# A change to a kernel

A Trainium2 kernel in raw Bass. Each change is traced through the code before it is run; then its result is given, and at the end why.

## The inputs

From the reference program:

~~~python
kernel_name = 'mk_adaln_ffn_d2_seqx_r4_e41d29'
~~~

The reference program's inputs, by name, type and shape:

~~~text
x: float32 [128, 64, 1024]
cond_512: float32 [128, 128]
L0_cond_weights: float32 [4, 64, 64, 3]
L0_cond_biases: float32 [4, 64]
L0_cond_mod_w: float32 [4, 64, 128]
L0_cond_mod_b: float32 [4, 64]
L0_ffn_A: float32 [4, 16, 1024]
L0_ffn_B: float32 [4, 1024, 16]
L0_ffn_Wr: float32 [4, 1024]
L1_cond_weights: float32 [4, 64, 64, 3]
L1_cond_biases: float32 [4, 64]
L1_cond_mod_w: float32 [4, 64, 128]
L1_cond_mod_b: float32 [4, 64]
L1_ffn_base_W: float32 [1024, 1024]
L1_ffn_router_W: float32 [8, 1024]
L1_ffn_lora_A: float32 [8, 1024, 16]
L1_ffn_lora_B: float32 [8, 16, 1024]
~~~

## The kernel

This version passes the check below. Parts that the changes do not touch are left out, as marked.

~~~python
from contextlib import ExitStack
import concourse.bass as bass
from concourse import mybir
F32 = mybir.dt.float32
F32R = mybir.dt.float32r
ALU = mybir.AluOpType
ACT = mybir.ActivationFunctionType
AX_X = mybir.AxisListType.X
P = 128
HALF = 64
PAD_LOGIT = -3.0e38
def build(nc, x, cond_t, conv_t, conv_b, mod_t, mod_b, ffn0_t, lora_b0, ffn1_t, lora_b1, experts, out):
    B, C, L = x.shape
    K = conv_t.shape[3]
    NL = conv_b.shape[2]
    (E0, E1), R = experts, lora_b0.shape[0] // experts[0]
    NPAIR = B // 2
    H = L // 2
    SCALE = 1.0 / float((C * K ** 2) ** 0.5)
    EPS = 1e-8
    N0 = E0 * R
    N1 = E1 * R
    PROJ0 = N0 + E0
    MIDS1 = N1 + E1
    WC = L + MIDS1
    KT = L // P
    IB = KT // 2
# ... lines 28 to 32 left out
    with ExitStack() as ctx:
        def sb(name, shape, dt=F32):
            return ctx.enter_context(nc.sbuf_tensor(name, shape, dt))
        def psum(name, shape):
            return ctx.enter_context(nc.psum_tensor(name, shape, F32))
        def sem(name):
            return ctx.enter_context(nc.semaphore(name))
        def sem_gs(name):
            return [[sem(f"{name}_g{g}_s{s}") for s in range(2)] for g in range(2)]
        def sem_gsl(name, layers):
            return [[[sem(f"{name}_g{g}_s{s}_l{l}") for l in range(layers)] for s in range(2)] for g in range(2)]
        TILES = {0: 0, 1: 2, 3: 6}
        NT = 10
        cw = [sb(f"conv_w_{h}", [P, 2, NT, P], F32R) for h in ("hi", "lo")]
        R2 = sb("layer2_w", [P, 2, 2, P])
        CV = sb("tiles_value", [P, 3 * 2 * P])
        CT = [sb(f"tiles_{h}", [P, 3 * 2 * P], F32R) for h in ("hi", "lo")]
# ... lines 50 to 56 left out
        PS = [sb(f"p_shifted_{h}", [P, 2, H + 2], F32R) for h in ("hi", "lo")]
        P3_ODD = H + 3
        P3 = [sb(f"p3_{h}", [P, 2, 2 * P3_ODD], F32R) for h in ("hi", "lo")]
        V = sb("layer_value", [P, 2, 2, H + 1])
        Y = sb("conv_out", [P, 2, H])
        yT = [sb(f"y_t_{h}", [P, KT, P], F32R) for h in ("hi", "lo")]
        XN = sb("x_rows_sb", [P, L])
        X1 = sb("x1_rows", [P, L])
        NTAB = 10
# ... lines 66 to 72 left out
        G = [sb("gated0_twice", [P, 2, N0]), sb("gated1", [P, 1, N1])]
        GT = [[sb(f"gated{g}_t_{h}", [P, P], F32R) for h in ("hi", "lo")] for g in range(2)]
# ... lines 75 to 81 left out
        gate_e = sb("gate_exp", [P, 2, 8])
# ... lines 83 to 91 left out
        SM_MIDS = (0, 136)
        SM_GT = 0
        SM_END = 416
# ... lines 95 to 117 left out
        value_done = sem_gsl("value_done", 3)
# ... lines 119 to 138 left out
        gated_done = [sem(f"gated_done_g{g}") for g in range(2)]
# ... lines 140 to 153 left out
        FL = 2 * NL
# ... lines 155 to 170 left out
        UP = {(-1, 0): (0, 1, 3), (0, 0): (3, 3, 1), (1, 0): (1, 0, 0),
              (-1, 1): (0, 0, 1), (0, 1): (1, 3, 3), (1, 1): (3, 1, 0)}
        UP_KEYS = list(UP)
        DOWN = {-2: (1, 0, 0), -1: (3, 1, 0), 0: (3, 3, 1), 1: (1, 3, 3), 2: (0, 1, 3), 3: (0, 0, 1)}
        DOWN_KEYS = list(DOWN)
        def fixed_quads():
            a = {(0, 0): None, (1, 0): 0, (0, 1): 0, (1, 1): 1}
            b = {(0, 0): 1, (1, 0): 2, (0, 1): 2, (1, 1): None}
            return [a, b]
        def adjoint_quads():
            res = []
            for top in (-1, 1):
                for j in (-1, 0):
                    res.append({(kh, mh): UP_KEYS.index((top - mh - j, kh)) if abs(top - mh - j) <= 1 else None
                                for kh in range(2) for mh in range(2)})
            return res
        def layer2_quads():
            a = {(0, 0): 0, (1, 0): 1, (0, 1): None, (1, 1): 0}
            b = {(0, 0): 2, (1, 0): None, (0, 1): 1, (1, 1): 2}
            return [a, b]
        def down_quads():
            res = []
            for j in range(4):
                d = {}
                for kh in range(2):
                    for mh in range(2):
                        pos = 2 * (j - 1) + (1 - kh)
                        h = pos - 2 * (1 - mh)
                        d[(kh, mh)] = DOWN_KEYS.index(h) if h in DOWN else None
                res.append(d)
            return res
        def n_of(g, it):
            return it + 1 if g == 0 else it
        def wait(eng, s, count):
            if isinstance(count, int) and count <= 0:
                return
            eng.wait_ge(s, count)
        def groups(it):
            if isinstance(it, int) and it == 0:
                return (0,)
            if isinstance(it, int) and it >= NPAIR:
                return (1,) if it == NPAIR else ()
            return (0, 1)
        def iterations(eng, body):
            body(0)
            body(1)
            with eng.Fori(2, NPAIR - 1) as it:
                body(it)
            body(NPAIR - 1)
            body(NPAIR)
        VALUE_N = (1, 6, 1)
        AFTER_BANK0, AFTER_ENDS = 5, 3
        LO_N = (1, 3)
        GATE_STEPS = (10, 13)
        N_PADS = 16
        def p3_top(h, s):
            return P3[h][0:C, s, 0:2 * (P3_ODD - 1)].rearrange("p (v m) -> p v m", v=2)[:, :, 0:H + 1]
        def p3_bottom(h, s, v):
            a = (P3_ODD, 0)[v]
            return P3[h][C:P, s, a:a + H]
# ... lines 231 to 245 left out
        WIDE = 3 + KT + 2
        EARLY = 8
        block = ctx.enter_context(nc.Block())
        @block.sync
        def _(sp):
# ... lines 251 to 259 left out
            def load_wide(j):
                _, buf, src = wide_part(j, 0)
                if j >= 2:
                    sp.wait_ge(su_wl, j - 1)
                sp.dma_start(buf, src).then_inc(ld_wide[j % 2], 16)
# ... lines 265 to 267 left out
            def load_doubled(it):
                if 0 not in groups(it):
                    return
                for s in range(2):
                    if isinstance(it, int) and it == 1:
                        sp.wait_ge(p0_ready[0][s], 1)
                    else:
                        wait(sp, p0_ready[1][s], it - 1)
                    src = x_rows[bass.ds(it * P + s * C, C), :]
                    sp.dma_start(X2[0:C, s, 1:L + 1], src).then_inc(x2_loaded[s], 16)
                    sp.dma_start(X2[C:P, s, 0:L], src).then_inc(x2_loaded[s], 16)
            def load_rows(it):
                if 0 not in groups(it):
                    return
                wait(sp, x1_kept, it * 32)
                sp.dma_start(XN[:, :], x_rows[bass.ds(it * P, P), :]).then_inc(xn_loaded, 16)
            load_doubled(0)
# ... lines 285 to 288 left out
            def body(it):
                load_doubled(it + 1)
                if 0 in groups(it):
                    if 0 in groups(it + 1):
                        for s in range(2):
                            sp.wait_ge(p0_ready[0][s], it + 2)
                    for b in range(2):
                        sp.wait_ge(x1_done[b], it + 1)
                    for s in range(2):
                        src = XN[s * C:(s + 1) * C, :]
                        sp.dma_start(X2[0:C, s, 1:L + 1], src).then_inc(x1_doubled[s], 16)
                        sp.dma_start(X2[C:P, s, 0:L], src).then_inc(x1_doubled[s], 16)
                if 1 in groups(it):
                    sp.wait_ge(out_done, it)
                    sp.dma_start(out_rows[bass.ds((it - 1) * P, P), :], Yf).then_inc(out_stored, 16)
                if 0 in groups(it):
                    for s in range(2):
                        rows = slice(s * C, (s + 1) * C)
                        sp.dma_start(X1[rows, :], XN[rows, :]).then_inc(x1_kept, 16)
                    for s in range(2):
                        sp.wait_ge(x1_doubled[s], (it + 1) * 32)
                    load_rows(it + 1)
# ... lines 311 to 313 left out
        def _(pool):
            nc.gpsimd.memset(ident[:, :], 0.0).then_inc(pool_step, 1)
            pool.wait_ge(pool_step, 1)
            nc.gpsimd.affine_select(out=ident[:, :], in_=ident[:, :], compare_op=ALU.not_equal, fill=1.0,
                                    base=0, pattern=[[-1, P]], channel_multiplier=1).then_inc(ident_done, 1)
            pads = [(P1[h][:, :, c:c + 1].bitcast(F32), 0.0) for h in range(2) for c in (0, H + 1)]
            pads += [(PS[h][rows, :, c:c + 1].bitcast(F32), 0.0) for h in range(2)
                     for rows, c in ((slice(0, C), H), (slice(C, P), 0))]
            pads += [(P3[h][:, :, c:c + 1].bitcast(F32), 0.0) for h in range(2) for c in (H, P3_ODD - 1)]
            pads += [(top_in[0][:, :], PAD_LOGIT), (top_two[0][:, :], PAD_LOGIT),
                     (top_in[1][:, :], -1.0), (top_two[1][:, :], -1.0)]
            assert len(pads) == N_PADS
            for n, (ap, value) in enumerate(pads):
                nc.gpsimd.memset(ap, value).then_inc(pads_done, 1)
                pool.wait_ge(pads_done, n + 1)
            pool.wait_ge(setup_done, 1)
            for s in range(2):
                nc.gpsimd.memset(X2[0:C, s, 0:1], 0.0).then_inc(pool_step, 1)
                pool.wait_ge(pool_step, 2 + 2 * s)
                nc.gpsimd.memset(X2[C:P, s, L:L + 1], 0.0).then_inc(pool_step, 1)
                pool.wait_ge(pool_step, 3 + 2 * s)
            def split(g, s, n):
                src = X2[:, s, 0:L + 1:2]
                style = pool_stage[:, g, s:s + 1].broadcast_to([P, H + 1])
                hi = P0[g][0][:, s, 0:H + 1]
                nc.gpsimd.tensor_tensor(hi, src, style, ALU.mult).then_inc(p0_part[g][s], 1)
                pool.wait_ge(p0_part[g][s], n * 2 - 1)
                nc.gpsimd.tensor_tensor(src, src, style, ALU.mult).then_inc(p0_part[g][s], 1)
                pool.wait_ge(p0_part[g][s], n * 2)
                nc.gpsimd.tensor_tensor(P0[g][1][:, s, 0:H + 1], src, hi.bitcast(F32), ALU.subtract
                                        ).then_inc(p0_ready[g][s], 1)
            def stage(g, pair, count):
                nc.gpsimd.tensor_copy(pool_stage[:, g, :], tab[:, g, T_S0, bass.ds(pair * 2, 2)]
                                      ).then_inc(pstage_done[g], 1)
                pool.wait_ge(pstage_done[g], count)
            def split0(it):
                stage(0, it, it + 1)
                for s in range(2):
                    pool.wait_ge(x2_loaded[s], (it + 1) * 32)
                    wait(pool, conv_done[0][s][0], it)
                    split(0, s, it + 1)
            def split1(it):
                stage(1, it - 1, it)
                for s in range(2):
                    pool.wait_ge(x1_doubled[s], it * 32)
                    wait(pool, conv_done[1][s][0], it - 1)
                    split(1, s, it)
            split0(0)
            split0(1)
            split1(1)
            with pool.Fori(2, NPAIR) as it:
                split0(it)
                split1(it)
            split1(NPAIR)
        @block.scalar
        def _(act):
            act.wait_ge(su_v, 1)
            nc.scalar.activation(dem, dem, ACT.Sqrt).then_inc(su_q, 1)
            def wide_hi(j):
                dst, src, _ = wide_part(j, 0)
                act.wait_ge(ld_wide[j % 2], 16 * (j // 2 + 1))
                nc.scalar.copy(dst, src).then_inc(su_wh, 1)
            for j in range(EARLY):
                wide_hi(j)
            act.wait_ge(setup_done, 1)
            def stage(g, it):
                if g not in groups(it):
                    return
                pair = it if g == 0 else it - 1
                for s in range(2):
                    wait(act, value_done[g][s][2], n_of(g, it) - 1)
                nc.scalar.copy(act_stage[:, g, :, :], tab[:, g, :, bass.ds(pair * 2, 2)]).then_inc(stage_done[g], 1)
                act.wait_ge(stage_done[g], n_of(g, it))
            def value0(g, s, it):
                if g not in groups(it):
                    return
                act.wait_ge(conv_done[g][s][0], n_of(g, it))
                if g == 1 and 0 in groups(it):
                    act.wait_ge(lo_done[0][s][1], (it + 1) * LO_N[1])
                if g == 0:
                    wait(act, lo_done[1][s][1], (it - 1) * LO_N[1])
                scale, bias = (act_stage[:, g, t, s:s + 1] for t in (T_SC0, T_B0))
                nc.scalar.activation(V[:, s, 0, 0:H], ring[:, s, 0, :], ACT.Identity, bias=bias, scale=scale
                                     ).then_inc(value_done[g][s][0], 1)
            def shift_hi(g, s, it):
                if g not in groups(it):
                    return
                act.wait_ge(hi_done[g][s][0], n_of(g, it))
                nc.scalar.copy(PS[0][0:C, s, 0:H], P1[0][C:P, s, 1:H + 1].bitcast(F32)).then_inc(shifted_hi[g][s], 1)
                nc.scalar.copy(PS[0][C:P, s, 1:H + 1], P1[0][0:C, s, 1:H + 1].bitcast(F32)
                               ).then_inc(shifted_hi[g][s], 1)
            def value12(g, s, it):
                if g not in groups(it):
                    return
                act.wait_ge(conv_done[g][s][1], n_of(g, it))
                def scaled(dst, src, bias, rows):
                    nc.scalar.activation(dst, src, ACT.Identity, bias=act_stage[rows, g, bias, s:s + 1],
                                         scale=act_stage[rows, g, T_SC2, s:s + 1]).then_inc(value_done[g][s][1], 1)
                every, top, bottom = slice(0, P), slice(0, C), slice(C, P)
                scaled(V[:, s, 1, 1:H], ring[:, s, 0, 1:H], T_BI, every)
                scaled(V[bottom, s, 1, 0:1], small[bottom, SM_END:SM_END + 1], T_AB, bottom)
                scaled(V[top, s, 1, H:H + 1], small[top, SM_END + 1:SM_END + 2], T_AB, top)
                scaled(V[:, s, 0, 1:H - 1], ring[:, s, 1, 1:H - 1], T_BI, every)
                scaled(V[:, s, 0, 0:1], ring[:, s, 1, 0:1], T_C0, every)
                scaled(V[:, s, 0, H - 1:H], ring[:, s, 1, H - 1:H], T_C1, every)
            def y2_hi_top(g, s, it):
                if g not in groups(it):
                    return
                act.wait_ge(value_done[g][s][1], n_of(g, it) * VALUE_N[1])
                nc.scalar.copy(p3_top(0, s), V[0:C, s, :, :]).then_inc(hi_done[g][s][1], 1)
            def value3(g, s, it):
                if g not in groups(it):
                    return
                act.wait_ge(conv_done[g][s][2], n_of(g, it))
                if g == 0 or (isinstance(it, int) and it == NPAIR):
                    wait(act, out_stored, (it - 1) * 16)
                nc.scalar.activation(Y[:, s, :], ring[:, s, 1, :], ACT.Identity, bias=bias_nat[:, g, 3:4],
                                     scale=act_stage[:, g, T_SC3, s:s + 1]).then_inc(value_done[g][s][2], 1)
            def r2_hi(g, it):
                if g not in groups(it):
                    return
                act.wait_ge(scaled_done[g], n_of(g, it))
                for s in range(2):
                    if g == 1 and 0 in groups(it):
                        act.wait_ge(conv_done[0][s][1], it + 1)
                    if g == 0:
                        wait(act, conv_done[1][s][1], it - 1)
                nc.scalar.copy(CT[0][:, 0:4 * P], CV[:, 0:4 * P]).then_inc(scaled_hi[g], 1)
            def part_a(g, it):
                if g not in groups(it):
                    return
                act.wait_ge(part_psum[g][0], n_of(g, it))
                nc.scalar.copy(CV[:, 0:4 * P], main[:, 0, :]).then_inc(part_copied[g], 1)
                nc.scalar.copy(CV[:, 4 * P:6 * P].rearrange("p (s n) -> p s n", s=2)[:, :, 0:C],
                               main[:, 0, 0:2 * P].rearrange("p (s n) -> p s n", s=2)[:, :, 0:C]
                               ).then_inc(part_copied[g], 1)
            def tiles_hi(g, it):
                if g not in groups(it):
                    return
                act.wait_ge(tile_summed[g], n_of(g, it) * 2)
                act.wait_ge(part_copied[g], n_of(g, it) * 2)
                nc.scalar.copy(CT[0][:, :], CV[:, :]).then_inc(tile_hi[g], 1)
            def turned_hi(g, s, it):
                if g not in groups(it):
                    return
                act.wait_ge(yt_psum[g][s], n_of(g, it))
                nc.scalar.copy(yT[0][:, :, s * C:(s + 1) * C], tr[:, :, :].rearrange("p b (h c) -> p (b h) c", h=2)
                               ).then_inc(yt_hi[g][s], 1)
            def mids_second(g, it):
                if g not in groups(it):
                    return
                n = (PROJ0, MIDS1)[g]
                act.wait_ge(mids_done[g], n_of(g, it))
                if g == 1 and 0 in groups(it):
                    act.wait_ge(gated_done[0], (it + 1) * 2)
                col = SM_MIDS[g] + n
                nc.scalar.copy(mids_lo[:, 0:n], small[:, col:col + n]).then_inc(mids_lo_copied[g], 1)
            def gate_exp(g, it):
                if g not in groups(it):
                    return
                act.wait_ge(negmax_done[g], n_of(g, it))
                nm, ne = ((N0, E0), (N1, E1))[g]
                nc.scalar.activation(gate_e[:, g, 0:ne], mids[:, nm:nm + ne], ACT.Exp, bias=neg_max[:, g:g + 1]
                                     ).then_inc(exp_done[g], 1)
            def gated_hi(g, it):
                if g not in groups(it):
                    return
                act.wait_ge(gt_psum[g], n_of(g, it))
                nc.scalar.copy(GT[g][0][:, :], small[:, SM_GT:SM_GT + P]).then_inc(gt_hi[g], 1)
            stage(0, 0)
            r2_hi(0, 0)
            part_a(0, 0)
            tiles_hi(0, 0)
            for s in range(2):
                value0(0, s, 0)
                shift_hi(0, s, 0)
            def body(it):
                stage(1, it)
                value12(0, 0, it)
                y2_hi_top(0, 0, it)
                value12(0, 1, it)
                r2_hi(1, it)
                y2_hi_top(0, 1, it)
                value0(1, 0, it)
                value0(1, 1, it)
                shift_hi(1, 0, it)
                value3(0, 0, it)
                part_a(1, it)
                shift_hi(1, 1, it)
                tiles_hi(1, it)
                value3(0, 1, it)
                stage(0, it + 1)
                if isinstance(it, int) and it == 0:
                    for j in range(EARLY, WIDE):
                        wide_hi(j)
                value12(1, 0, it)
                turned_hi(0, 0, it)
                y2_hi_top(1, 0, it)
                value12(1, 1, it)
                r2_hi(0, it + 1)
                turned_hi(0, 1, it)
                y2_hi_top(1, 1, it)
                value3(1, 0, it)
                mids_second(0, it)
                gate_exp(0, it)
                part_a(0, it + 1)
                value3(1, 1, it)
                gated_hi(0, it)
                turned_hi(1, 0, it)
                tiles_hi(0, it + 1)
                value0(0, 0, it + 1)
                turned_hi(1, 1, it)
                shift_hi(0, 0, it + 1)
                value0(0, 1, it + 1)
                shift_hi(0, 1, it + 1)
                mids_second(1, it)
                gate_exp(1, it)
                gated_hi(1, it)
            iterations(act, body)
        @block.vector
        def _(dve):
            chain = [0]
            def link(ins):
                chain[0] += 1
                ins.then_inc(dve_step, 1)
                dve.wait_ge(dve_step, chain[0])
            dve.wait_ge(ld_small, 16 * 9)
            link(nc.vector.tensor_tensor(squares, Vf[:, 0:FL * K * C], Vf[:, 0:FL * K * C], ALU.mult))
            for d in range(2):
                nc.vector.tensor_reduce(w2t[:, :, d, :], squares.rearrange("p (n k c) -> p n c k", n=FL, k=K), AX_X,
                                        ALU.add).then_inc(su_w2, 1)
# ... lines 545 to 577 left out
            def settle(steps):
                chain[0] += steps
                dve.wait_ge(dve_step, chain[0])
            def wide_lo(j):
                dve.wait_ge(su_wh, j + 1)
                hi, src, _ = wide_part(j, 0)
                nc.vector.tensor_tensor(wide_part(j, 1)[0], src, hi.bitcast(F32), ALU.subtract).then_inc(su_wl, 1)
# ... lines 585 to 650 left out
            nc.vector.memset(top_q[:, :], 0.0).then_inc(setup_done, 1)
            def split0(g, s, it):
                if g not in groups(it):
                    return
                n = n_of(g, it)
                value, hi, lo = V[:, s, 0, 0:H], P1[0][:, s, 1:H + 1], P1[1][:, s, 1:H + 1]
                dve.wait_ge(value_done[g][s][0], n)
                nc.vector.tensor_copy(hi, value).then_inc(hi_done[g][s][0], 1)
                dve.wait_ge(hi_done[g][s][0], n)
                nc.vector.tensor_tensor(lo, value, hi.bitcast(F32), ALU.subtract).then_inc(lo_done[g][s][0], 1)
            def shift_lo(g, s, it):
                if g not in groups(it):
                    return
                dve.wait_ge(lo_done[g][s][0], n_of(g, it))
                nc.vector.tensor_copy(PS[1][0:C, s, 0:H], P1[1][C:P, s, 1:H + 1].bitcast(F32)
                                      ).then_inc(shifted_lo[g][s], 1)
                nc.vector.tensor_copy(PS[1][C:P, s, 1:H + 1], P1[1][0:C, s, 1:H + 1].bitcast(F32)
                                      ).then_inc(shifted_lo[g][s], 1)
            def split12(g, s, it):
                if g not in groups(it):
                    return
                n = n_of(g, it)
                dve.wait_ge(value_done[g][s][1], n * VALUE_N[1])
                for v in range(2):
                    nc.vector.tensor_copy(p3_bottom(0, s, v), V[C:P, s, v, 0:H]).then_inc(hi_bottom_done[g][s], 1)
                for v in range(2):
                    dve.wait_ge(hi_bottom_done[g][s], n * 2 - 1 + v)
                    nc.vector.tensor_tensor(p3_bottom(1, s, v), V[C:P, s, v, 0:H], p3_bottom(0, s, v).bitcast(F32),
                                            ALU.subtract).then_inc(lo_done[g][s][1], 1)
                dve.wait_ge(hi_done[g][s][1], n)
                nc.vector.tensor_tensor(p3_top(1, s), V[0:C, s, :, :], p3_top(0, s).bitcast(F32), ALU.subtract
                                        ).then_inc(lo_done[g][s][1], 1)
            def scale_r2(g, it):
                if g not in groups(it):
                    return
                dve.wait_ge(stage_done[g], n_of(g, it))
                if g == 1 and 0 in groups(it):
                    dve.wait_ge(tile_lo[0], it + 1)
                if g == 0:
                    wait(dve, tile_lo[1], it - 1)
                nc.vector.tensor_tensor(CV[:, 0:4 * P].rearrange("p (k s n) -> p k s n", k=2, s=2),
                                        R2[:, g, :, None, :].broadcast_to([P, 2, 2, P]),
                                        act_stage[:, g, T_SC1, None, :, None].broadcast_to([P, 2, 2, P]), ALU.mult
                                        ).then_inc(scaled_done[g], 1)
            def r2_lo(g, it):
                if g not in groups(it):
                    return
                dve.wait_ge(scaled_hi[g], n_of(g, it))
                nc.vector.tensor_tensor(CT[1][:, 0:4 * P], CV[:, 0:4 * P], CT[0][:, 0:4 * P].bitcast(F32),
                                        ALU.subtract).then_inc(scaled_lo[g], 1)
            def sum_tiles(g, it):
                if g not in groups(it):
                    return
                dve.wait_ge(part_psum[g][1], n_of(g, it))
                dve.wait_ge(part_copied[g], n_of(g, it) * 2)
                nc.vector.tensor_tensor(CV[:, 0:4 * P], CV[:, 0:4 * P], main[:, 1, :], ALU.add
                                        ).then_inc(tile_summed[g], 1)
                nc.vector.tensor_copy(CV[:, 4 * P:6 * P].rearrange("p (s n) -> p s n", s=2)[:, :, C:P],
                                      main[:, 1, 2 * P:4 * P].rearrange("p (s n) -> p s n", s=2)[:, :, C:P]
                                      ).then_inc(tile_summed[g], 1)
            def tiles_lo(g, it):
                if g not in groups(it):
                    return
                dve.wait_ge(tile_hi[g], n_of(g, it))
                nc.vector.tensor_tensor(CT[1][:, :], CV[:, :], CT[0][:, :].bitcast(F32), ALU.subtract
                                        ).then_inc(tile_lo[g], 1)
            def turned_lo(g, s, it):
                if g not in groups(it):
                    return
                dve.wait_ge(yt_hi[g][s], n_of(g, it))
                cols = slice(s * C, (s + 1) * C)
                nc.vector.tensor_tensor(yT[1][:, :, cols], tr[:, :, :].rearrange("p b (h c) -> p (b h) c", h=2),
                                        yT[0][:, :, cols].bitcast(F32), ALU.subtract).then_inc(yt_lo[g][s], 1)
            def gating(g, it):
                if g not in groups(it):
                    return
                n = n_of(g, it)
                count = [0]
                def step(ins):
                    count[0] += 1
                    ins.then_inc(gate_step[g], 1)
                    dve.wait_ge(gate_step[g], (n - 1) * GATE_STEPS[g] + count[0])
                def settle():
                    nc.vector.memset(wait_taker[:, :], 0.0)
                dve.wait_ge(mids_lo_copied[g], n)
                col = SM_MIDS[g]
                ne = (E0, E1)[g]
                nm = (N0, N1)[g]
                step(nc.vector.tensor_tensor(mids[:, 0:nm + ne], small[:, col:col + nm + ne], mids_lo[:, 0:nm + ne],
                                             ALU.add))
                logits = mids[:, nm:nm + ne]
                e = gate_e[:, g, 0:ne]
                if g == 0:
                    step(nc.vector.tensor_copy(top_in[0][:, 0:ne], logits))
                    settle()
                    step(nc.vector.max(top_max[:, :], top_in[0][:, :]))
                    nc.vector.tensor_scalar(neg_max[:, 0:1], top_max[:, 0:1], -1.0, None, ALU.mult
                                            ).then_inc(negmax_done[0], 1)
                else:
                    step(nc.vector.tensor_reduce(top_max[:, 0:1], logits, AX_X, ALU.max))
                    nc.vector.tensor_scalar(neg_max[:, 1:2], top_max[:, 0:1], -1.0, None, ALU.mult
                                            ).then_inc(negmax_done[1], 1)
                    dve.wait_ge(exp_done[1], n)
                    step(nc.vector.tensor_reduce(gate_s[:, 1:2], e, AX_X, ALU.add))
                    step(nc.vector.reciprocal(gate_r[:, 1:2], gate_s[:, 1:2]))
                    step(nc.vector.tensor_scalar(top_in[1][:, 0:ne], e, gate_r[:, 1:2], None, ALU.mult))
                    settle()
                    step(nc.vector.max(top_max[:, :], top_in[1][:, :]))
                step(nc.vector.tensor_copy(top_two[g][:, 0:2], top_max[:, 0:2]))
                settle()
                step(nc.vector.match_replace(out=top_q[:, :], in_to_replace=top_two[g][:, :],
                                             in_values=top_in[g][:, :], imm_value=3.0e38))
                step(nc.vector.tensor_tensor(gate_m[:, 0:ne], top_q[:, 0:ne], top_in[g][:, 0:ne], ALU.not_equal))
                if g == 0:
                    dve.wait_ge(exp_done[0], n)
                    step(nc.vector.tensor_tensor(gate[:, 0:ne], gate_m[:, 0:ne], e, ALU.mult))
                else:
                    step(nc.vector.tensor_tensor(gate[:, 0:ne], gate_m[:, 0:ne], top_in[1][:, 0:ne], ALU.mult))
                step(nc.vector.tensor_reduce(gate_s[:, g:g + 1], gate[:, 0:ne], AX_X, ALU.add))
                step(nc.vector.reciprocal(gate_r[:, g:g + 1], gate_s[:, g:g + 1]))
                step(nc.vector.tensor_scalar(gate[:, 0:ne], gate[:, 0:ne], gate_r[:, g:g + 1],
                                             (LORA0_SCALE, LORA1_SCALE)[g], ALU.mult, ALU.mult))
                for d in range(2 - g):
                    nc.vector.tensor_tensor(G[g][:, d, :].rearrange("p (e r) -> p e r", e=ne),
                                            mids[:, 0:nm].rearrange("p (e r) -> p e r", e=ne),
                                            gate[:, 0:ne, None].broadcast_to([P, ne, R]), ALU.mult
                                            ).then_inc(gated_done[g], 1)
                assert count[0] == GATE_STEPS[g]
            def gated_lo(g, it):
                if g not in groups(it):
                    return
                dve.wait_ge(gt_hi[g], n_of(g, it))
                nc.vector.tensor_tensor(GT[g][1][:, :], small[:, SM_GT:SM_GT + P], GT[g][0][:, :].bitcast(F32),
                                        ALU.subtract).then_inc(gt_lo[g], 1)
            def add_out(it):
                if 1 not in groups(it):
                    return
                dve.wait_ge(ffn_done[1], it)
                dve.wait_ge(x1_kept, it * 32)
                nc.vector.tensor_tensor(Y[:, :, :], X1[:, :].rearrange("p (b n) -> p b n", b=2), main[:, :, :],
                                        ALU.add).then_inc(out_done, 1)
            def add_x1(it):
                if 0 not in groups(it):
                    return
                dve.wait_ge(ffn_done[0], it + 1)
                dve.wait_ge(xn_loaded, (it + 1) * 16)
                for b in range(2):
                    cols = slice(b * H, (b + 1) * H)
                    nc.vector.tensor_tensor(XN[:, cols], XN[:, cols], ring[:, b, 1, :], ALU.add
                                            ).then_inc(x1_done[b], 1)
            scale_r2(0, 0)
            r2_lo(0, 0)
            sum_tiles(0, 0)
            tiles_lo(0, 0)
            for s in range(2):
                split0(0, s, 0)
                shift_lo(0, s, 0)
            def body(it):
                scale_r2(1, it)
                split12(0, 0, it)
                r2_lo(1, it)
                split12(0, 1, it)
                split0(1, 0, it)
                split0(1, 1, it)
                shift_lo(1, 0, it)
                sum_tiles(1, it)
                shift_lo(1, 1, it)
                tiles_lo(1, it)
                scale_r2(0, it + 1)
                if isinstance(it, int) and it == 0:
                    for j in range(EARLY, WIDE):
                        wide_lo(j)
                turned_lo(0, 0, it)
                split12(1, 0, it)
                turned_lo(0, 1, it)
                r2_lo(0, it + 1)
                split12(1, 1, it)
                gating(0, it)
                sum_tiles(0, it + 1)
                gated_lo(0, it)
                turned_lo(1, 0, it)
                tiles_lo(0, it + 1)
                split0(0, 0, it + 1)
                turned_lo(1, 1, it)
                shift_lo(0, 0, it + 1)
                add_x1(it)
                split0(0, 1, it + 1)
                shift_lo(0, 1, it + 1)
                gating(1, it)
                gated_lo(1, it)
                add_out(it)
            iterations(dve, body)
        @block.tensor
        def _(pe):
            pe.wait_ge(ld_small, 16 * 9)
            for n in range(FL):
                last = nc.tensor.matmul(s_psum[:, n, :], mw_t[:, n, :, :].rearrange("p d c -> p (d c)"), cond_sb,
                                        start=True, stop=True)
            last.then_inc(su_s, 1)
            pe.wait_ge(su_ss, FL + 1)
            for n in range(FL):
                last = nc.tensor.matmul(d_psum[:, n, :], w2t[0:C, n, :, :].rearrange("p d c -> p (d c)"),
                                        styles_sq[0:C, n, :], start=True, stop=True)
# ... lines 854 to 864 left out
            def product(dst, w, x, first, last):
                nc.tensor.matmul(dst, w[0], x[0], start=first, stop=False)
                nc.tensor.matmul(dst, w[0], x[1], start=False, stop=False)
                return nc.tensor.matmul(dst, w[1], x[0], start=False, stop=last)
            def tile(g, n):
                return [cw[h][:, g, n, :] for h in range(2)]
            def build_tiles(g, it):
                if g not in groups(it):
                    return
                pe.wait_ge(scaled_lo[g], n_of(g, it))
                if g == 1:
                    wait(pe, out_done, it - 1)
                    if 0 in groups(it):
                        pe.wait_ge(tile_summed[0], (it + 1) * 2)
                else:
                    wait(pe, tile_summed[1], (it - 1) * 2)
                for k in range(2):
                    for y in range(2):
                        last = product(main[:, k, y * 2 * P:(y + 1) * 2 * P], tile(g, TILES[1] + 2 * y + k),
                                       [CT[h][:, k * 2 * P:(k + 1) * 2 * P] for h in range(2)], True, True)
                    last.then_inc(part_psum[g][k], 1)
            def chain(dst, g, src, s, parts):
                for m, (t, col) in enumerate(parts):
                    last = product(dst, tile(g, t), [src[h][:, s, col:col + H] for h in range(2)],
                                   m == 0, m == len(parts) - 1)
                return last
            def conv0(g, s, it):
                if g not in groups(it):
                    return
                pe.wait_ge(p0_ready[g][s], n_of(g, it))
                if g == 1 and 0 in groups(it):
                    pe.wait_ge(value_done[0][s][1], (it + 1) * VALUE_N[1] - AFTER_BANK0)
                chain(ring[:, s, 0, :], g, P0[g], s, ((0, 0), (1, 1))).then_inc(conv_done[g][s][0], 1)
            def conv12(g, s, it):
                if g not in groups(it):
                    return
                n = n_of(g, it)
                pe.wait_ge(hi_done[g][s][0], n)
                pe.wait_ge(lo_done[g][s][0], n)
                pe.wait_ge(shifted_hi[g][s], n * 2)
                pe.wait_ge(shifted_lo[g][s], n * 2)
                pe.wait_ge(tile_lo[g], n)
                if g == 0:
                    wait(pe, x1_done[s], it)
                elif 0 in groups(it):
                    pe.wait_ge(value_done[0][s][2], it + 1)
                def sample_tile(y):
                    return [CT[h][:, (2 * y + s) * P:(2 * y + s + 1) * P] for h in range(2)]
                for bank, src in ((0, P1), (1, PS)):
                    for y in range(2):
                        product(ring[:, s, bank, :], sample_tile(y), [src[h][:, s, y:y + H] for h in range(2)],
                                y == 0, y == 1)
                if s == 1:
                    pe.wait_ge(value_done[g][0][1], n * VALUE_N[1] - AFTER_ENDS)
                elif g == 1 and 0 in groups(it):
                    pe.wait_ge(value_done[0][1][1], (it + 1) * VALUE_N[1] - AFTER_ENDS)
                product(small[:, SM_END:SM_END + 2], sample_tile(2), [P1[h][:, s, 1:H + 1:H - 1] for h in range(2)],
                        True, True).then_inc(conv_done[g][s][1], 1)
            def conv3(g, s, it):
                if g not in groups(it):
                    return
                n = n_of(g, it)
                pe.wait_ge(hi_done[g][s][1], n)
                pe.wait_ge(hi_bottom_done[g][s], n * 2)
                pe.wait_ge(lo_done[g][s][1], n * LO_N[1])
                t = TILES[3]
                chain(ring[:, s, 1, :], g, P3, s, ((t, P3_ODD - 1), (t + 1, 0), (t + 2, P3_ODD), (t + 3, 1))
                      ).then_inc(conv_done[g][s][2], 1)
            def turn(g, s, it):
                if g not in groups(it):
                    return
                pe.wait_ge(value_done[g][s][2], n_of(g, it))
                if s == 1:
                    pe.wait_ge(yt_hi[g][0], n_of(g, it))
                    pe.wait_ge(yt_lo[g][0], n_of(g, it))
                for b in range(IB):
                    last = nc.tensor.transpose(tr[:, b, :], Y[:, s, b * P:(b + 1) * P], ident[:, :])
                last.then_inc(yt_psum[g][s], 1)
            def project(g, it):
                if g not in groups(it):
                    return
                for s in range(2):
                    pe.wait_ge(yt_hi[g][s], n_of(g, it))
                    pe.wait_ge(yt_lo[g][s], n_of(g, it))
                if g == 0 and 1 in groups(it):
                    pe.wait_ge(value_done[1][1][1], it * VALUE_N[1] - AFTER_ENDS)
                if g == 1 and isinstance(it, int) and it == 1:
                    pe.wait_ge(su_wl, WIDE)
                n, col = (PROJ0, MIDS1)[g], SM_MIDS[g]
                w = w_mids[g]
                for t in range(KT):
                    both = w[:, t, :, :].rearrange("p h n -> p (h n)")
                    last = nc.tensor.matmul(small[:, col:col + 2 * n], yT[0][:, t, :], both,
                                            start=(t == 0), stop=False)
                    last = nc.tensor.matmul(small[:, col:col + n], yT[1][:, t, :], w[:, t, 0, :],
                                            start=False, stop=(t == KT - 1))
                last.then_inc(mids_done[g], 1)
            def turn_gated(g, it):
                if g not in groups(it):
                    return
                pe.wait_ge(gated_done[g], n_of(g, it) * (2 - g))
                nc.tensor.transpose(small[:, SM_GT:SM_GT + P], G[g][:, :, :].rearrange("p d n -> p (d n)"), ident[:, :]
                                    ).then_inc(gt_psum[g], 1)
            def lora0(n, it):
                if 0 not in groups(it):
                    return
                pe.wait_ge(gt_hi[0], it + 1)
                pe.wait_ge(gt_lo[0], it + 1)
                for h in range(2):
                    last = nc.tensor.matmul(ring[:, n, 1, :], GT[0][h][:, :], b0s[:, n * H:(n + 1) * H],
                                            start=(h == 0), stop=(h == 1))
                if n == 1:
                    last.then_inc(ffn_done[0], 1)
            def base(n, it):
                if 1 not in groups(it):
                    return
                wait(pe, out_done, it - 1)
                pe.wait_ge(tile_summed[1], it * 2)
                if 0 in groups(it + 1):
                    pe.wait_ge(tile_summed[0], (it + 2) * 2)
                for t in range(KT):
                    product(main[:, n, :], [yT[h][:, t, :] for h in range(2)],
                            [w1[h][:, t, n * H:(n + 1) * H] for h in range(2)], t == 0, False)
            def lora1(it):
                if 1 not in groups(it):
                    return
                pe.wait_ge(gt_hi[1], it)
                pe.wait_ge(gt_lo[1], it)
                for n in range(2):
                    last = product(main[:, n, :], [GT[1][h][:, :] for h in range(2)],
                                   [b1s[h][:, n * H:(n + 1) * H] for h in range(2)], False, True)
                last.then_inc(ffn_done[1], 1)
            build_tiles(0, 0)
            conv0(0, 0, 0)
            conv0(0, 1, 0)
            def body(it):
                conv12(0, 0, it)
                conv12(0, 1, it)
                conv0(1, 0, it)
                conv0(1, 1, it)
                conv3(0, 0, it)
                build_tiles(1, it)
                conv3(0, 1, it)
                conv12(1, 0, it)
                turn(0, 0, it)
                conv12(1, 1, it)
                turn(0, 1, it)
                conv3(1, 0, it)
                project(0, it)
                build_tiles(0, it + 1)
                conv3(1, 1, it)
                turn_gated(0, it)
                turn(1, 0, it)
                conv0(0, 0, it + 1)
                turn(1, 1, it)
                lora0(0, it)
                lora0(1, it)
                conv0(0, 1, it + 1)
                project(1, it)
                base(0, it)
                turn_gated(1, it)
                base(1, it)
                lora1(it)
            iterations(pe, body)
_INS = ["x", "cond_t", "conv_t", "conv_b", "mod_t", "mod_b", "ffn0_t", "lora_b0", "ffn1_t", "lora_b1"]
def layouts(x, cond, conv_w, conv_b, mod_w, mod_b, A0, B0, Wr0, base_w, rout_w, A1, B1):
    import numpy as np
    x, cond, A0, B0, Wr0, base_w, rout_w, A1, B1 = (np.asarray(a) for a in (x, cond, A0, B0, Wr0, base_w, rout_w,
                                                                            A1, B1))
    conv_w, conv_b, mod_w, mod_b = (np.stack([np.asarray(a) for a in v]) for v in (conv_w, conv_b, mod_w, mod_b))
    L = x.shape[2]
    def by_position(a):
        return a.reshape(L // 256, 128, 2, -1)[:, :, ::-1].transpose(0, 2, 1, 3).reshape(L // 128, 128, -1)
    return [x, cond.T, conv_w.transpose(3, 0, 1, 4, 2), conv_b.transpose(0, 2, 1),
# ... lines 1039 to 1043 left out
def kernel(x, cond_512, L0_cond_weights, L0_cond_biases, L0_cond_mod_w, L0_cond_mod_b, L0_ffn_A, L0_ffn_B, L0_ffn_Wr,
# ... lines 1045 to 1054 left out
    for name, value in zip(_INS, values):
        a = np.ascontiguousarray(value)
        arrays["in_" + name] = a
        args.append(nc.dram_tensor("in_" + name, a.shape, mybir.dt.from_np(a.dtype), kind="ExternalInput").ap())
    out = nc.dram_tensor("out_x", arrays["in_x"].shape, F32, kind="ExternalOutput").ap()
# ... lines 1060 to 1063 left out
~~~

## The check

Each version is built for the chip and then run in the instruction-level simulator with its race detector on. The run must end, and the outputs must be finite and agree with the reference within bounds. A version can fail by a data race, a semaphore race, a deadlock, NaN or inf, wrong values, a read of memory that it has not written, or a refusal by the build. The simulator fills memory that was never written with NaN and refuses most reads of bytes that still belong to an earlier tile.

## Change 1, to the kernel above

~~~diff
--- before.py
+++ after.py
@@ -487,48 +487,51 @@
             for s in range(2):
                 value0(0, s, 0)
                 shift_hi(0, s, 0)
+            for s in range(2):
+                value12(0, s, 0)
+                y2_hi_top(0, s, 0)
             def body(it):
-                stage(1, it)
-                value12(0, 0, it)
-                y2_hi_top(0, 0, it)
-                value12(0, 1, it)
-                r2_hi(1, it)
-                y2_hi_top(0, 1, it)
                 value0(1, 0, it)
                 value0(1, 1, it)
                 shift_hi(1, 0, it)
-                value3(0, 0, it)
                 part_a(1, it)
                 shift_hi(1, 1, it)
                 tiles_hi(1, it)
+                value3(0, 0, it)
                 value3(0, 1, it)
                 stage(0, it + 1)
                 if isinstance(it, int) and it == 0:
                     for j in range(EARLY, WIDE):
                         wide_hi(j)
+                turned_hi(0, 0, it)
+                turned_hi(0, 1, it)
                 value12(1, 0, it)
-                turned_hi(0, 0, it)
                 y2_hi_top(1, 0, it)
                 value12(1, 1, it)
                 r2_hi(0, it + 1)
-                turned_hi(0, 1, it)
+                mids_second(0, it)
                 y2_hi_top(1, 1, it)
+                value0(0, 0, it + 1)
+                gate_exp(0, it)
                 value3(1, 0, it)
-                mids_second(0, it)
-                gate_exp(0, it)
                 part_a(0, it + 1)
+                shift_hi(0, 0, it + 1)
+                tiles_hi(0, it + 1)
+                gated_hi(0, it)
                 value3(1, 1, it)
-                gated_hi(0, it)
                 turned_hi(1, 0, it)
-                tiles_hi(0, it + 1)
-                value0(0, 0, it + 1)
                 turned_hi(1, 1, it)
-                shift_hi(0, 0, it + 1)
+                stage(1, it + 1)
                 value0(0, 1, it + 1)
                 shift_hi(0, 1, it + 1)
                 mids_second(1, it)
                 gate_exp(1, it)
+                value12(0, 0, it + 1)
+                y2_hi_top(0, 0, it + 1)
+                r2_hi(1, it + 1)
+                value12(0, 1, it + 1)
                 gated_hi(1, it)
+                y2_hi_top(0, 1, it + 1)
             iterations(act, body)
         @block.vector
         def _(dve):
@@ -805,11 +808,9 @@
             for s in range(2):
                 split0(0, s, 0)
                 shift_lo(0, s, 0)
+            for s in range(2):
+                split12(0, s, 0)
             def body(it):
-                scale_r2(1, it)
-                split12(0, 0, it)
-                r2_lo(1, it)
-                split12(0, 1, it)
                 split0(1, 0, it)
                 split0(1, 1, it)
                 shift_lo(1, 0, it)
@@ -821,23 +822,27 @@
                     for j in range(EARLY, WIDE):
                         wide_lo(j)
                 turned_lo(0, 0, it)
+                turned_lo(0, 1, it)
                 split12(1, 0, it)
-                turned_lo(0, 1, it)
                 r2_lo(0, it + 1)
                 split12(1, 1, it)
+                split0(0, 0, it + 1)
                 gating(0, it)
                 sum_tiles(0, it + 1)
+                shift_lo(0, 0, it + 1)
+                tiles_lo(0, it + 1)
                 gated_lo(0, it)
                 turned_lo(1, 0, it)
-                tiles_lo(0, it + 1)
-                split0(0, 0, it + 1)
                 turned_lo(1, 1, it)
-                shift_lo(0, 0, it + 1)
                 add_x1(it)
                 split0(0, 1, it + 1)
                 shift_lo(0, 1, it + 1)
+                scale_r2(1, it + 1)
                 gating(1, it)
+                split12(0, 0, it + 1)
+                r2_lo(1, it + 1)
                 gated_lo(1, it)
+                split12(0, 1, it + 1)
                 add_out(it)
             iterations(dve, body)
         @block.tensor
@@ -894,6 +899,8 @@
                 pe.wait_ge(p0_ready[g][s], n_of(g, it))
                 if g == 1 and 0 in groups(it):
                     pe.wait_ge(value_done[0][s][1], (it + 1) * VALUE_N[1] - AFTER_BANK0)
+                if g == 0:
+                    wait(pe, value_done[1][s][1], (it - 1) * VALUE_N[1] - AFTER_BANK0)
                 chain(ring[:, s, 0, :], g, P0[g], s, ((0, 0), (1, 1))).then_inc(conv_done[g][s][0], 1)
             def conv12(g, s, it):
                 if g not in groups(it):
@@ -914,6 +921,8 @@
                     for y in range(2):
                         product(ring[:, s, bank, :], sample_tile(y), [src[h][:, s, y:y + H] for h in range(2)],
                                 y == 0, y == 1)
+                if g == 0 and s == 0:
+                    wait(pe, gated_done[1], it - 1)
                 if s == 1:
                     pe.wait_ge(value_done[g][0][1], n * VALUE_N[1] - AFTER_ENDS)
                 elif g == 1 and 0 in groups(it):
@@ -963,6 +972,8 @@
                 if g not in groups(it):
                     return
                 pe.wait_ge(gated_done[g], n_of(g, it) * (2 - g))
+                if g == 1 and 0 in groups(it + 1):
+                    pe.wait_ge(value_done[0][1][1], (it + 2) * VALUE_N[1] - AFTER_ENDS)
                 nc.tensor.transpose(small[:, SM_GT:SM_GT + P], G[g][:, :, :].rearrange("p d n -> p (d n)"), ident[:, :]
                                     ).then_inc(gt_psum[g], 1)
             def lora0(n, it):
@@ -970,19 +981,21 @@
                     return
                 pe.wait_ge(gt_hi[0], it + 1)
                 pe.wait_ge(gt_lo[0], it + 1)
+                if 1 in groups(it):
+                    pe.wait_ge(value_done[1][n][2], it)
                 for h in range(2):
                     last = nc.tensor.matmul(ring[:, n, 1, :], GT[0][h][:, :], b0s[:, n * H:(n + 1) * H],
                                             start=(h == 0), stop=(h == 1))
                 if n == 1:
                     last.then_inc(ffn_done[0], 1)
-            def base(n, it):
+            def base(n, tiles, it):
                 if 1 not in groups(it):
                     return
                 wait(pe, out_done, it - 1)
                 pe.wait_ge(tile_summed[1], it * 2)
                 if 0 in groups(it + 1):
                     pe.wait_ge(tile_summed[0], (it + 2) * 2)
-                for t in range(KT):
+                for t in tiles:
                     product(main[:, n, :], [yT[h][:, t, :] for h in range(2)],
                             [w1[h][:, t, n * H:(n + 1) * H] for h in range(2)], t == 0, False)
             def lora1(it):
@@ -997,33 +1010,36 @@
             build_tiles(0, 0)
             conv0(0, 0, 0)
             conv0(0, 1, 0)
+            conv12(0, 0, 0)
+            conv12(0, 1, 0)
             def body(it):
-                conv12(0, 0, it)
-                conv12(0, 1, it)
                 conv0(1, 0, it)
                 conv0(1, 1, it)
+                build_tiles(1, it)
                 conv3(0, 0, it)
-                build_tiles(1, it)
                 conv3(0, 1, it)
+                turn(0, 0, it)
                 conv12(1, 0, it)
-                turn(0, 0, it)
+                turn(0, 1, it)
                 conv12(1, 1, it)
-                turn(0, 1, it)
+                project(0, it)
+                conv0(0, 0, it + 1)
                 conv3(1, 0, it)
-                project(0, it)
                 build_tiles(0, it + 1)
                 conv3(1, 1, it)
                 turn_gated(0, it)
                 turn(1, 0, it)
-                conv0(0, 0, it + 1)
-                turn(1, 1, it)
                 lora0(0, it)
                 lora0(1, it)
+                turn(1, 1, it)
                 conv0(0, 1, it + 1)
                 project(1, it)
-                base(0, it)
+                base(0, range(KT), it)
+                conv12(0, 0, it + 1)
+                conv12(0, 1, it + 1)
+                base(1, range(KT // 2), it)
                 turn_gated(1, it)
-                base(1, it)
+                base(1, range(KT // 2, KT), it)
                 lora1(it)
             iterations(pe, body)
 _INS = ["x", "cond_t", "conv_t", "conv_b", "mod_t", "mod_b", "ffn0_t", "lora_b0", "ffn1_t", "lora_b1"]
~~~

### Trace

1. Hunks in order, placement only.
- ACT: `value12(0,s)` and `y2_hi_top(0,s)` for pair it+1, with `stage(1,it+1)` and `r2_hi(1,it+1)`, move to the end of the previous body. A prologue covers pair 0. `value0(0,0,it+1)` rises and `value3(0,0)` falls. Touched, among others: V, Y, P3[0], CT[0], act_stage.
- DVE: the same rotation of `split12(0,s)`, `scale_r2(1)`, `r2_lo(1)`. Touched: P3, CV, CT[1].
- PE `conv0`: new wait on value_done[1][s][1] for g=0 (ring bank 0).
- PE `conv12`: new wait on gated_done[1] before `small` is written, for g=0, s=0.
- `turn_gated(1)`: new wait on value_done[0][1][1].
- `lora0`: new wait on value_done[1][n][2] (ring bank 1).
- `base` takes a tile range; PE order is rotated, and base(1) is split around `turn_gated(1)`.

2. Trip bounds. body(0) calls the g=1 helpers with 1, where `groups(1)` is (0, 1). The Fori uses 2..NPAIR-2, so it+1 is at most NPAIR-1 and both groups exist. body(NPAIR-1) sees groups(NPAIR)=(1,), so g=0 helpers return and g=1 ones run. body(NPAIR) sees (). Each pair gets exactly one call per helper: `stage(1,·)`, `scale_r2(1,·)` and `r2_*(1,·)` cover 1..NPAIR, and `conv12(0,·)` covers 0..NPAIR-1.

3. Ring bank 0. `conv0(0,s,it+1)` overwrites what `value12(1,s,it)` reads. The wait becomes it*6-5: skipped at it=0 (-5), 1 at it=1, 7 at it=2. The first `scaled` of value12 is the only one reading `ring[:, s, 0, ...]`, and its completion gives exactly that count. `conv0(1,s,it)` has the mirror wait (it+1)*6-5. At NPAIR it has none, but `conv3(1,s,NPAIR-1)` earlier on PE waited for lo_done[1][s][1], which follows all of value12. Closed.

4. Ring bank 1. Writers are conv12, conv3 and lora0. Does lora0, now before `turn(1,1,it)`, overwrite conv3(1,1) before value3 reads it? `pe.wait_ge(value_done[1][n][2], it)` closes that. `conv12(0,s,it+1)` waits x1_done[s] >= it+1, after add_x1's read. `conv12(1,s,it)` waits value_done[0][s][2] >= it+1. At NPAIR the latter is absent; the last reader is add_x1(NPAIR-1), and lo_done[1][s][0] comes from a later instruction in DVE's strict FIFO.

5. `small`, one bank holding mids, GT and ends. A PE write beside a read of the same bank collides, per the Trainium skill on PSUM.
- `conv12(0,0,it+1)` follows project(1,it). Readers of mids 1 are mids_second(1) and the first gating step. The wait is gated_done[1] >= it, and gating(1) increments once per pair (`range(2 - g)`). Closed. At it=0 it is skipped; the last readers are gated_hi/lo(0,0), already waited for by lora0.
- `conv12(0,1,it+1)` waits (it+2)*6-3 on value_done[0][0][1]; ops 2 and 3 of value12 read the ends.
- `turn_gated(1,it)` waits (it+2)*6-3 on value_done[0][1][1], so these ends have been read.
- `conv12(1,0,it+1)` follows lora1(it), which waited for gt_hi[1] and gt_lo[1].
- project(0) waits it*6-3 for group 1's last ends. project(1) follows lora0's GT waits. Closed.

6. `main`. Base(1) is cut at KT//2. `t == 0` starts only in the first half. Between halves only `small` is written, and base(0) to lora1 is interrupted only by ring and small. The Trainium skill on PSUM says a start flag clears bits of its own bank, so the partial sums survive. build_tiles(0,it+1) precedes base and is drained by the tile_summed[0] wait. build_tiles(1,it+1) waits out_done >= it.

7. V, P1, PS. `value0(0,0,it+1)` waits lo_done[1][0][1] >= it*3, after split12(1,0,it) read V. P1 and PS slot 0 are rewritten only after conv0(0,0,it+1), which PE issues after conv12(1,1,it); MATMULs complete in program order. split0(1,s,it+1) follows conv0(1,s,it+1), later than conv12(0,s,it+1) for the same reason. value12(0,s) rewrites V half 0 after conv12 waited for lo_done[0][s][0]. Closed.

8. P3, Y, yT, tr. y2_hi_top(0,s,it+1) needs conv12(0,s,it+1), behind conv3(1,·,it). y2_hi_top(1,s,it) needs conv12(1,s,it), behind both conv3(0,·). value3(1,s) needs conv3(1,s), behind turn(0,1). value3(0,s) waits for out_stored. turn(1,0) is behind project(0), whose yt waits free tr and whose reads free yT. turn(0,0,it+1) is behind lora1(it) and project(1,it).

9. CV, CT, act_stage. scale_r2(1,it+1) waits tile_lo[0] >= it+2, incremented by tiles_lo(0,it+1) earlier on DVE. r2_hi(1,it+1) waits for both conv_done[0][s][1] >= it+2, so CT has been read. At NPAIR these waits drop: could CT still be read by conv12(1,s,NPAIR-1)? ACT's own value12(1,s,NPAIR-1) waited for conv_done[1][s][1] first. stage(1,it+1) waits for both value3(1,s,it).

10. Cycles at the end of a body. ACT's r2_hi(1,it+1) needs conv12(0,1,it+1), which needs value12(0,0,it+1), earlier on ACT, and x1_done, earlier on DVE. conv12(0,0,it+1) needs gating(1,it), which needs mids_second(1) and gate_exp(1), both before value12(0,0) on ACT, and scale_r2(1), satisfied. turn_gated(1) needs value12(0,1,it+1), before gated_hi(1) on ACT. split12(0,0) and r2_lo(1) precede gated_lo(1) without needing it. Acyclic.

11. Cycles mid-body. value0(0,0,it+1) precedes gate_exp(0); its conv0 needs split1(it) and load_doubled(it+1), already reachable, not gating(0). tiles_hi(0,it+1) needs sum_tiles after gating(0), whose exp is earlier on ACT. gated_hi(0) needs conv3(1,1), whose split12(1,1) is earlier on DVE. lora0(1) needs value3(1,1), just after gated_hi(0), and gt_lo, which DVE reaches. turned_hi(0,1) needs turn(0,1) behind conv12(1,0); its inputs are value3(0,0) and tile_lo[1], both earlier. Sync stores out(it) after x1_done and out_done, before value3(0,0,it+1) needs it. No cycle.

12. Weights. project(0,0) waits for yt_lo, still after every `wide_lo` on DVE; base is behind project(1,1) with su_wl. `wide_part` is left out, but the order relative to it is kept.

13. The riskiest access is the early `small` write by conv12(0,0,it+1), closed by `wait(pe, gated_done[1], it - 1)`; next is lora0 over ring bank 1, closed by its value_done wait. No open fault remains, so the forecast is a pass.

Verdict before the run: it passes the check (chance of passing: 88 in 100).

### Result

The version passed the check.

## Why change 1 passed

A near version failed with a data race:

~~~text
PsumBankConflict: PSUM bank conflict (core 0): PE WRITE(psum_conv) and the earlier Activation READ(psum_conv) both use PSUM bank 3, partitions 0-31, and nothing orders them: the earlier instruction is Activation instruction #113 and engine PE is only synchronized with Activation instructions through #112.
Prior Instruction I-582 : ACT Activation wait:S[conv_done_g1_s1_l2]>=1 out=[dt.float32@conv_out_set+512:[[1024, 128], [1, 512]]] in=[dt.float32@psum_conv_set+1536:[[2048, 128], [1, 512]], dt.float32@conv_bias_set+7:[[8, 128], [1, 1]], dt.float32@act_stage_set+31:[[40, 128], [1, 1]], 0] func=ActivationFunctionType.Identity  update:S[value_done_g1_s1_l2]++1
[cut]
~~~

From that version to this one:

~~~diff
--- before.py
+++ after.py
@@ -982,4 +982,6 @@
                 pe.wait_ge(gt_hi[0], it + 1)
                 pe.wait_ge(gt_lo[0], it + 1)
+                if 1 in groups(it):
+                    pe.wait_ge(value_done[1][n][2], it)
                 for h in range(2):
                     last = nc.tensor.matmul(ring[:, n, 1, :], GT[0][h][:, :], b0s[:, n * H:(n + 1) * H],
~~~

The place most easily broken is `lora0(1, it)`, which overwrites `ring[:, 1, 1, :]` while ACT's `value3(1, 1, it)` may still read it.

In the kernel before the change, two things ordered the pair. `turn(1, 1, it)` came before `lora0` on PE and waited for `value_done[1][1][2]`. On ACT, `value3(1, 1, it)` preceded `gated_hi(0, it)`, so the `gt_hi[0]` wait covered it as well.

The change removes both: `lora0` now precedes `turn(1, 1, it)`, and `gated_hi(0, it)` precedes `value3(1, 1, it)`. `turn(1, 0, it)` still protects n = 0. For n = 1 the order now rests on `pe.wait_ge(value_done[1][n][2], it)`.

The near version lacks exactly that wait. Its message names the ACT read at `psum_conv_set+1536`. With 512 fp32 values per bank that is bank 3, which is s = 1, bank 1. The read updates `value_done_g1_s1_l2`, so it is `value3(1, 1, 1)`. PE was synchronized only through ACT #112, and the read is #113; #112 is likely `gated_hi(0, 1)`.

The message supplies the rule that two engines' accesses to one PSUM bank and partition group must be ordered. The PSUM page says such an overlap raises a collision on the chip. That is not run here.

The trace in hindsight. The forecast was right. Step 4 decided it: it saw `lora0` moved ahead of `turn(1,1,it)` and closed the risk with the `value_done[1][n][2]` wait, which the near version's failure confirms. It did not mention that the ACT swap also took away the `gt_hi[0]` cover, though step 11 noted `value3(1,1)` "just after gated_hi(0)". Step 13 ranked the early `small` write first and this access second; the run pair tests only the second. The pass agrees with the acyclic order in steps 10 and 11 under the inputs run. Step 12 touches `wide_part`, which is left out, but uses only the order of calls.

To carry over. When a PSUM write is moved ahead of an instruction whose wait ordered it after a reader, recheck that reader against the waits left, and check whether the reader's own queue was also reordered past the instruction that those waits cover.
